# A change to a kernel

A Trainium2 kernel in raw Bass. Each change is traced through the code before it is run; then its result is given, and at the end why.

## The inputs

From the reference program:

~~~python
kernel_name = 'mk_conv_preact_d2_conv_nchw512_r2_324dd7'
~~~

The reference program's inputs, by name, type and shape:

~~~text
x: float32 [4, 256, 32, 32]
L0_conv_h_qkv_w: float32 [256, 384]
L0_conv_h_proj_w: float32 [128, 128]
L0_conv_h_proj_b: float32 [128]
L0_conv_l_q_w: float32 [256, 128]
L0_conv_l_kv_w: float32 [256, 256]
L0_conv_l_proj_w: float32 [128, 128]
L0_conv_l_proj_b: float32 [128]
L1_conv_weight: float32 [256, 256, 3, 3]
L1_conv_bias: float32 [256]
L1_conv_mask_weight: float32 [256]
L1_conv_filter: float32 [256, 1]
~~~

## The kernel

This version passes the check below. Parts that the changes do not touch are left out, as marked.

~~~python
from contextlib import ExitStack
import concourse.bass as bass
from concourse import mybir
F32 = mybir.dt.float32
F32R = mybir.dt.float32r
I32 = mybir.dt.int32
ALU = mybir.AluOpType
ACT = mybir.ActivationFunctionType
AX_X = mybir.AxisListType.X
P = 128
B, C, H, W = 4, 256, 32, 32
KT = C // P
HW = H * W
WS = 2
NW = WS * WS
HG, WG = H // WS, W // WS
G = HG * WG
HALF = 512
HEADS, HD = 4, 32
SCALE = HD ** -0.5
MT = G // P
LT = HEADS * MT
SC = 3 * HD
SM = SC + 2
NB = HW // P
TAPS = 9
POS = 4
ROWS = 3
WT = W // 2
RING = 3
GROUP = 8
EPS = 1e-5
ROUND = 12582912.0
MAGIC = 0x5F3759DF
IX_SUM = float(W * H * (H + 1) // 2)
LIN = 2.0 / (H - 1)
C_ID, C_GRP, C_HEAD, C_ONE = 0, P, 2 * P, 2 * P + HD
C_IX = C_ONE + HD
C_POS = C_IX + H
C_ALL = C_POS + H
SEL_COLS = NW * P
WQ, WK, WV, WLQ, WLK, WLV = (P * i for i in range(6))
WCOLS = 6 * P
LA_SLOT = (0, 1, 2, 0, 1, 2, 0, 1)
ST_SLOT = (0, 1, 0, 1, 1, 0, 2, 1)
PB_SLOT = (0, 1, 0, 2)
V_SUM, V_DIFF, V_LEFT, V_RIGHT = range(POS)
EVENTS = KT * POS
POS_MM = KT * ROWS * 3
OUT_MM = POS * POS_MM
CONV_MM = KT * OUT_MM
ROW_ORDER = ((0, -1, 1), (-1, 1, 0))
RAW_TAPS = TAPS * C
EARLY = 8
REST = (4, 3, 5, 3, 4, 8)
FRONT = (0, 0, 0, 0, 8, 5, 5, 5, 5, 5, 6, 10, 23)
WARM = (5, 0, 0, 0, 0, 0, 6, 1, 2, 4, 4)
N_GN, N_MASK, N_SOFT, N_POOL, N_BLOCKS, N_FOLD = 20, 17, 7, 4, 3, 4
GN_SENT, SOFT_READ = 4, 2
def wait_count(eng, sem, n):
    if not (isinstance(n, int) and n <= 0):
        eng.wait_ge(sem, n)
class Chain:
    def __init__(self, eng, sem, length, image):
        self.eng, self.sem, self.base, self.length, self.n = eng, sem, image * length, length, 0
    def __call__(self, ins):
        self.n += 1
        ins.then_inc(self.sem, 1)
        if self.n < self.length:
            self.eng.wait_ge(self.sem, self.base + self.n)
def build(nc, x, wqkv, whp, wlp, bh, bl, cw, cb, mw, filt, consts, selectors, out):
    with ExitStack() as ctx:
        def sb(name, shape, dt=F32):
            return ctx.enter_context(nc.sbuf_tensor(name, shape, dt))
        def sem(name):
            return ctx.enter_context(nc.semaphore(name))
# ... lines 77 to 87 left out
        xn = sb("xn", [P, KT, HW])
        p_w = sb("p_w", [P, HW], F32R)
        pool_hi, pool_lo = [p_w[:, i * KT * G:(i + 1) * KT * G].rearrange("p (k g) -> p k g", k=KT) for i in range(2)]
        q_w = sb("q_w", [P, HW])
        k_w = sb("k_w", [P, HW])
        v_w = sb("v_w", [P, HW])
        qs = sb("qs", [P, HEADS, HW], F32R)
        ks = sb("ks", [P, HEADS, G], F32R)
        lv = sb("lv", [P, MT, P])
        probs_at = nc.sbuf_base
        probs = sb("probs", [P, LT, HW])
        qk = probs[:, LT - NW:LT, :]
        xn_hi, xn_lo = [nc.alloc_sbuf_tensor_at(name, [P, KT, HW], F32R, offset=probs_at + (LT - NW + i * KT) * HW * 4)
                        for i, name in enumerate(("xn_hi", "xn_lo"))]
        pv = (q_w[:], k_w[:], xn[:, 0], xn[:, 1])
        lq_hi, lq_lo = probs[:, 0].bitcast(F32R), probs[:, 1]
        lk_hi, lk_lo = probs[:, 2, 0:G].bitcast(F32R), probs[:, 2, G:2 * G]
        lm_hi, lm_lo = probs[0:NB * HEADS, 3, 0:P].bitcast(F32R), probs[0:NB * HEADS, 3, P:2 * P]
        raw = probs[:, 2:4].rearrange("p a b -> p (a b)")
        raw_w = raw[:, 0:KT * WCOLS].rearrange("p (k n) -> p k n", k=KT)
        raw_sel = raw[:, KT * WCOLS:KT * WCOLS + SEL_COLS]
        s_soft = k_w[:].rearrange("p (n j r) -> p n j r", n=NB, j=NW)
        s_exp, s_hi = s_soft[:, :, :, 0:HEADS], s_soft[:, :, :, HEADS:2 * HEADS]
        s_max = sb("s_max", [P, NB, HEADS])
        s_den = sb("s_den", [P, NB, HEADS])
        l_max = sb("l_max", [P, P])
# ... lines 114 to 127 left out
        cps = ctx.enter_context(nc.psum_tensor("cps", [P, 2, HALF], F32))
        slot = [ctx.enter_context(nc.psum_tensor(f"slot{i}", [P, 2, HALF], F32)) for i in range(3)]
# ... lines 130 to 137 left out
        ones = sem("ones")
        gn_c = [sem("gn1_c"), sem("gn2_c")]
        gn_pe = [sem("gn1_pe"), sem("gn2_pe")]
        mask_c, soft_c, pool_c = sem("mask_c"), sem("soft_c"), sem("pool_c")
        xhi_ready, xn_ready = sem("xhi_ready"), sem("xn_ready")
        xlo_ready = sem("xlo_ready")
        proj_pe = sem("proj_pe")
        qkv_sb = sem("qkv_sb")
        lq_act, lq_dve = sem("lq_act"), sem("lq_dve")
        lk_act, lk_dve = sem("lk_act"), sem("lk_dve")
        stacked, max_stacked = sem("stacked"), sem("max_stacked")
        prod_ready = sem("prod_ready")
        ssum_pe, ssum_sb = sem("ssum_pe"), sem("ssum_sb")
        stok_pe, sexp = sem("stok_pe"), sem("sexp")
        pt_pe, pt_act = sem("pt_pe"), sem("pt_act")
        la_pe, la_max = sem("la_pe"), sem("la_max")
        lmt_pe, lm_dve = sem("lmt_pe"), sem("lm_dve")
        pb_pe, pv_ready = sem("pb_pe"), sem("pv_ready")
        pv_pool, pv_dve = sem("pv_pool"), sem("pv_dve")
        st_pe, st_exp = sem("st_pe"), sem("st_exp")
# ... lines 158 to 164 left out
        block = ctx.enter_context(nc.Block())
        def img(b, k, lo=0, n=HW):
            at = (b % RING) * KT * HW + k * HW + lo
            return xy[:, at:at + n]
        def run(step):
            for b in range(B):
                step(b, b == 0, b == B - 1)
        @block.sync
        def _(sp):
            def load(b):
                for k in range(KT):
                    sp.dma_start(img(b, k), x[b, k]).then_inc(x_in[b] if b else x_in[0][k], 16)
            load(0)
            sp.dma_start(cst[:], consts).then_inc(cst_in, 16)
            for c0, src in zip((WQ, WLQ, WLK), wqkv):
                for k in range(KT):
                    sp.dma_start(raw_w[:, k, c0:c0 + src.shape[2]], src[k]).then_inc(w_in, 16)
            for dst, src in ((raw_sel, selectors), (w_out[:, 0], whp), (w_out[:, 1], wlp), (bias[:, 0:1], bh),
                             (bias[:, 1:2], bl), (cbias[:], cb), (mwf[:, 0], mw), (mwf[:, 1], filt)):
                sp.dma_start(dst, src).then_inc(c_in, 16)
            def store(b, o):
                sp.wait_ge(conv_out, b * EVENTS + (o + 1) * POS)
                sp.dma_start(out[b, o], img(b, o)).then_inc(out_done, 16)
            def stack(b):
                def rows(to, part, parts):
                    sp.dma_start(to[HD * part:HD * (part + 1)].bitcast(F32), parts.bitcast(F32)).then_inc(stacked, 16)
                sp.wait_ge(lq_act, b + 1)
                rows(qs, 0, lq_hi)
                rows(qs, 2, lq_hi)
                sp.wait_ge(lq_dve, b + 1)
                rows(qs, 1, lq_lo)
                sp.wait_ge(lk_act, b * 2 + 1)
                rows(ks, 0, lk_hi)
                rows(ks, 1, lk_hi)
                sp.wait_ge(lk_dve, b + 1)
                rows(ks, 2, lk_lo)
            def stack_maxima(b):
                sp.wait_ge(lm_dve, (b + 1) * 2)
                for i, t in enumerate((lm_hi, lm_lo)):
                    sp.dma_start(qs[SC + i:SC + i + 1].bitcast(F32), t.bitcast(F32)).then_inc(max_stacked, 16)
            def step(b, first, last):
                if not first:
                    store(b - 1, 0)
                if not last:
                    stack(b + 1)
                    stack_maxima(b + 1)
                if not first:
                    store(b - 1, 1)
                if b + RING - 1 < B and not first:
                    sp.wait_ge(out_done, b * KT * 16)
                    load(b + RING - 1)
            for k in range(KT):
                sp.dma_start(raw_cw[:, k].rearrange("p r d c -> p (r d c)"), cw[k]).then_inc(cw_in, 16)
            stack(0)
            load(1)
            load(2)
            stack_maxima(0)
            run(step)
            for o in range(KT):
                store(B - 1, o)
            sp.wait_ge(out_done, B * KT * 16)
        CONST_LOADS = 8 * 16
        STACK, MAX_STACK = 6 * 16, 2 * 16
        @block.gpsimd
        def _(pool):
            def mask_sum(b, pooled):
                pool.wait_ge(mask_c, (b + 1) * N_MASK)
                pool.wait_ge(pool_c, pooled * N_POOL)
                for k in range(KT):
                    nc.gpsimd.tensor_tensor(mask[:, k].rearrange("p (h w) -> p h w", h=H),
# ... lines 235 to 237 left out
            def products(b):
                for j in range(NW):
                    nc.gpsimd.tensor_tensor(
                        qk[:, j].rearrange("p (n w) -> p n w", n=NW),
                        q_w[:].rearrange("p (n w) -> p n w", n=NW),
                        k_w[:, j * G:(j + 1) * G].unsqueeze(1).to_broadcast([P, NW, G]),
                        ALU.mult).then_inc(prod_ready, 1)
            def conv_weights(k):
                pool.wait_ge(cw_in, KT * 16)
                taps = raw_cw[:, k].rearrange("p r d c -> p d r c")
                done = k * 10
                def link(ins, wait):
                    ins.then_inc(cw_split, 1)
                    if wait:
                        pool.wait_ge(cw_split, done + wait)
                def high(pos, tap):
                    return nc.gpsimd.tensor_scalar(cw_hi[:, k, pos], taps[:, tap], 1.0, 0.0, ALU.mult, ALU.add)
# ... lines 255 to 267 left out
                link(high(V_DIFF, 0), 10)
                for pos, tap in ((V_SUM, 2), (V_DIFF, 0)):
                    low(pos, tap).then_inc(cw_ready, 1)
            def step(b, first, last):
                pool.wait_ge(proj_pe, b * 5 + 5)
                pool.wait_ge(qkv_sb, b * 3 + 2)
                wait_count(pool, mask_c, b * N_MASK)
                products(b)
                if first:
                    conv_weights(1)
                else:
                    mask_sum(b - 1, b + 1)
                pool.wait_ge(pv_ready, b * NW + 2)
                nc.gpsimd.tensor_tensor(pv[0], pv[0], pv[1], ALU.add).then_inc(pv_pool, 1)
            nc.gpsimd.memset(l_max[:], 0.0).then_inc(zeroed, 1)
            pool.wait_ge(w_split, 1)
            nc.gpsimd.tensor_tensor(w_lo[:], raw_w, w_hi[:].bitcast(F32), ALU.subtract).then_inc(w_split, 1)
            pool.wait_ge(w_split, 2)
            pool.wait_ge(pool_c, N_POOL)
            conv_weights(0)
            run(step)
            mask_sum(B - 1, B)
        @block.scalar
        def _(act):
# ... lines 292 to 298 left out
            def normalise_first():
                act.wait_ge(gn_c[0], N_GN)
                for k in range(KT):
                    scaled(0, k, xn_hi).then_inc(xhi_ready, 1)
            def normalise(b):
                act.wait_ge(gn_c[0], (b + 1) * N_GN)
                act.wait_ge(xlo_ready, b * KT)
                act.wait_ge(pool_c, b * N_POOL)
# ... lines 307 to 310 left out
                for k in range(KT):
                    act.wait_ge(xn_ready, b * KT + k + 1)
                    nc.scalar.copy(xn_hi[:, k], xn[:, k]).then_inc(xhi_ready, 1)
            def projections(b, first):
                wait_count(act, lpv_pe, b)
                act.wait_ge(proj_pe, b * 5 + 1)
                nc.scalar.copy(lq_hi, flat[0]).then_inc(lq_act, 1)
                act.wait_ge(proj_pe, b * 5 + 2)
                nc.scalar.copy(lk_hi, slot[1][:, 0, 0:G]).then_inc(lk_act, 1)
                nc.scalar.activation(lv[:].rearrange("p a b -> p (a b)"), slot[1][:, 1, 0:MT * P], ACT.Copy,
                                     scale=1.0 / NW).then_inc(lk_act, 1)
                wait_count(act, y_ready, b * KT)
                for i, (src, dst) in enumerate(((flat[2], q_w), (flat[0], k_w), (flat_cps if first else flat[1], v_w))):
                    act.wait_ge(proj_pe, b * 5 + i + 3)
                    nc.scalar.copy(dst[:], src).then_inc(qkv_sb, 1)
            def normalise_y(b, normalised):
                act.wait_ge(gn_c[1], (b + 1) * N_GN)
                act.wait_ge(xlo_ready, normalised * KT)
                act.wait_ge(pool_c, normalised * N_POOL)
                for k in range(KT):
                    nc.scalar.activation(xn[:, k], img(b, k), ACT.Identity, bias=gn[1][:, 6, k:k + 1],
                                         scale=gn[1][:, 5, k:k + 1]).then_inc(yn_ready, 1)
            def rectify(b, k):
                act.wait_ge(masked, b * KT + k + 1)
# ... lines 335 to 337 left out
                for k in range(KT):
                    act.wait_ge(v_f32, b * POS + phase * KT + k + 1)
                    nc.scalar.copy(v_hi[:, k, 2 * phase:2 * phase + 2].rearrange("p a b -> p (a b)"),
                                   mask[:, k]).then_inc(v_act, 1)
            def exp_scores(b, tiles):
                for i in tiles:
                    act.wait_ge(st_pe, b * LT + i + 1)
                    nc.scalar.activation(probs[:, i], flat[ST_SLOT[i]], ACT.Exp, scale=SCALE / NW)\
                        .then_inc(st_exp, 1)
            def step(b, first, last):
                if first:
                    act.wait_ge(w_in, 3 * KT * 16)
                    nc.scalar.copy(w_hi[:], raw_w).then_inc(w_split, 1)
                    normalise_first()
                projections(b, first)
                if not first:
                    normalise_y(b - 1, b + 1)
                    rectify(b - 1, 0)
                act.wait_ge(ssum_pe, b + 1)
                nc.scalar.copy(q_w[:], flat_cps if first else flat[0]).then_inc(ssum_sb, 1)
                if not first:
                    rectify(b - 1, 1)
                act.wait_ge(soft_c, b * N_SOFT + SOFT_READ)
                nc.scalar.activation(s_exp, s_exp, ACT.Exp, scale=SCALE).then_inc(sexp, 1)
                if not first:
                    conv_high(b - 1, 0)
                exp_scores(b, range(2))
                if not first:
                    conv_high(b - 1, 1)
                exp_scores(b, range(2, LT - NW))
                act.wait_ge(pt_pe, b + 1)
                nc.scalar.copy(p_w[:], flat[2]).then_inc(pt_act, 1)
                exp_scores(b, range(LT - NW, LT))
                if not last:
                    normalise(b + 1)
# ... lines 373 to 379 left out
        def _(dve):
# ... lines 381 to 424 left out
            def pooling(b):
                link = Chain(dve, pool_c, N_POOL, b)
                link(nc.vector.tensor_tensor(pool_t, xn[:, :, 0:2 * G], xn[:, :, 2 * G:4 * G], ALU.add))
                link(nc.vector.tensor_tensor(pool_s, pool_t[:, :, 0:G], pool_t[:, :, G:2 * G], ALU.add))
                link(nc.vector.tensor_copy(pool_hi[:], pool_s))
                link(nc.vector.tensor_tensor(pool_lo[:], pool_s, pool_hi[:].bitcast(F32), ALU.subtract))
# ... lines 431 to 444 left out
            def mask_parts(b):
                link = Chain(dve, mask_c, N_MASK, b)
                link.n = 1
                dve.wait_ge(mask_c, b * N_MASK + 1)
                g = gn[1]
                both = [t[:].rearrange("p k s n -> p (k s) n") for t in (rc, rw)]
                m4 = mu[:].rearrange("p k s -> p (k s)")
                link(nc.vector.tensor_tensor(both[1], both[0],
                                             cst[:, C_IX:C_IX + H].unsqueeze(1).to_broadcast([P, 2 * KT, H]), ALU.mult))
                link(nc.vector.tensor_reduce(m4, both[1], AX_X, ALU.add))
                link(nc.vector.tensor_tensor(sx[:, 0], mv[1][:, :, 0], g[:, 0], ALU.subtract))
                link(nc.vector.scalar_tensor_tensor(sx[:, 0], sx[:, 0], float(HW), g[:, 5], ALU.mult, ALU.mult))
                link(nc.vector.tensor_scalar(sx[:, 0], sx[:, 0], 1e-9, None, ALU.max))
                link(nc.vector.reciprocal(sx[:, 1], sx[:, 0]))
                link(nc.vector.tensor_tensor(sx[:, 1], sx[:, 1], g[:, 5], ALU.mult))
                link(nc.vector.scalar_tensor_tensor(mu[:], g[:, 0].unsqueeze(2).to_broadcast([P, KT, 2]), -IX_SUM,
                                                    mu[:], ALU.mult, ALU.add))
                link(nc.vector.tensor_tensor(mu[:], mu[:], sx[:, 1].unsqueeze(2).to_broadcast([P, KT, 2]), ALU.mult))
                link(nc.vector.tensor_scalar(m4, m4, 1.0, float(H), ALU.max, ALU.min))
                link(nc.vector.tensor_scalar(m4, m4, ROUND, -ROUND, ALU.add, ALU.add))
                link(nc.vector.tensor_scalar(m4, m4, LIN, -1.0 - LIN, ALU.mult, ALU.add))
                link(nc.vector.tensor_tensor(both[0], cst[:, C_POS:C_POS + H].unsqueeze(1).to_broadcast([P, 2 * KT, H]),
                                             m4.unsqueeze(2).to_broadcast([P, 2 * KT, H]), ALU.subtract))
                link(nc.vector.scalar_tensor_tensor(both[1], both[0], -1.0, both[0], ALU.mult, ALU.max))
                link(nc.vector.tensor_tensor(rw[:].rearrange("p k s n -> p k (s n)"),
                                             rw[:].rearrange("p k s n -> p k (s n)"),
                                             mwf[:, 2].unsqueeze(2).to_broadcast([P, KT, 2 * H]), ALU.mult))
                link(nc.vector.tensor_scalar(rw[:, :, 0], rw[:, :, 0], 1.0, None, ALU.add))
                assert link.n == N_MASK
# ... lines 474 to 494 left out
            def conv_low(b, k, phase):
                dve.wait_ge(v_act, b * POS + phase * KT + k + 1)
                part = slice(2 * phase, 2 * phase + 2)
                nc.vector.tensor_tensor(v_lo[:, k, part].rearrange("p a b -> p (a b)"), mask[:, k],
                                        v_hi[:, k, part].rearrange("p a b -> p (a b)").bitcast(F32),
                                        ALU.subtract).then_inc(v_dve, 1)
            def query_lo(b):
                dve.wait_ge(lq_act, b + 1)
                nc.vector.tensor_tensor(lq_lo, flat[0], lq_hi.bitcast(F32), ALU.subtract).then_inc(lq_dve, 1)
            def key_lo(b):
                dve.wait_ge(lk_act, b * 2 + 2)
                nc.vector.tensor_tensor(lk_lo, slot[1][:, 0, 0:G], lk_hi.bitcast(F32), ALU.subtract).then_inc(lk_dve, 1)
            def maxima(b, blocks):
                for n in blocks:
                    dve.wait_ge(la_pe, b * NB + n + 1)
                    nc.vector.tensor_reduce(l_max[:, bass.ds(n, HEADS, step=NB)],
                                            flat[LA_SLOT[n]].rearrange("p (h m) -> p h m", h=HEADS), AX_X, ALU.max,
                                            negate=True).then_inc(la_max, 1)
            def maxima_parts(b):
                dve.wait_ge(lmt_pe, b + 1)
                rows = slot[2][0:NB * HEADS, 0, 0:P]
                nc.vector.tensor_copy(lm_hi, rows).then_inc(lm_dve, 1)
                dve.wait_ge(lm_dve, b * 2 + 1)
                nc.vector.tensor_tensor(lm_lo, rows, lm_hi.bitcast(F32), ALU.subtract).then_inc(lm_dve, 1)
            def window_softmax(b):
                link = Chain(dve, soft_c, N_SOFT, b)
# ... lines 521 to 553 left out
            def carry():
                nc.vector.memset(idle[:], 0.0)
            def masks(b, meanwhile=lambda: None, afterwards=lambda: None):
                dve.wait_ge(y_ready, (b + 1) * KT)
                carry()
# ... lines 559 to 565 left out
            def front(b, older=None, first=False):
                def older_result(e):
                    if older is not None:
                        conv_result(older, (POS + e,))
                query_lo(b)
                key_lo(b)
                if not first:
                    masks(b - 1)
                    mask_parts(b - 1)
                maxima(b, range(6))
                older_result(V_SUM)
                maxima(b, range(6, NB))
                maxima_parts(b)
                older_result(V_DIFF)
                if not first:
                    for k in range(KT):
                        masked_image(b - 1, k)
                    conv_tiles(b - 1, 0, 0)
                window_softmax(b)
                if not first:
# ... lines 586 to 593 left out
                if not first:
                    for k in range(KT):
                        conv_low(b - 1, k, 1)
            def step(b, first, last):
                late = b + 1 == RING
                stats = Statistics(b + 1, 0)
                def next_statistics():
                    if not last:
                        dve.wait_ge(x_in[b + 1], KT * 16)
                        stats.of_channels()
                if not late:
                    next_statistics()
                for j in range(NW):
                    if j == 2:
                        if not first:
                            conv_result(b - 1, (V_SUM,))
                        if late:
                            next_statistics()
                        if not last:
                            stats.of_groups()
                    dve.wait_ge(pb_pe, b * NW + j + 1)
                    nc.vector.tensor_tensor(
                        pv[j].rearrange("p (n w) -> p n w", n=NW),
                        flat[PB_SLOT[j]].rearrange("p (n w) -> p n w", n=NW),
                        v_w[:, j * G:(j + 1) * G].unsqueeze(1).to_broadcast([P, NW, G]),
                        ALU.mult).then_inc(pv_ready, 1)
                dve.wait_ge(pv_ready, (b + 1) * NW)
                nc.vector.tensor_tensor(pv[2], pv[2], pv[3], ALU.add).then_inc(pv_dve, 1)
                dve.wait_ge(pv_dve, b * 2 + 1)
                dve.wait_ge(pv_pool, b + 1)
                nc.vector.tensor_tensor(q_w[:], pv[0], pv[2], ALU.add).then_inc(pv_dve, 1)
                if not last:
                    stats.scale_and_bias()
                if not first:
                    conv_result(b - 1, (V_DIFF,))
                link = Chain(dve, blocks_c, N_BLOCKS, b)
                blocks = v_w[:].rearrange("p (n c) -> p n c", c=HD)
                inv = s_den[:].rearrange("p n h -> p (n h)")
                for half in range(2):
                    h = slice(half * HALF, (half + 1) * HALF)
                    dve.wait_ge(lden_pe, b * 2 + half + 1)
                    ins = nc.vector.transpose(v_w[:, h], flat[2][:, h])
                link(ins)
                link(nc.vector.reciprocal(inv, blocks[:, :, 0]))
                link(nc.vector.transpose(blocks, inv.unsqueeze(2).to_broadcast([P, HW // HD, HD])))
                residual(b, 0, 1)
                dve.wait_ge(blocks_c, (b + 1) * N_BLOCKS)
                dve.wait_ge(lpv_pe, b + 1)
                nc.vector.tensor_tensor(k_w[:], flat[0], v_w[:], ALU.mult).then_inc(lnorm, 1)
                if not last:
                    split_input(b + 1)
                residual(b, 1, 2)
                if not last:
                    pooling(b + 1)
                if not first:
                    conv_result(b - 1, (V_LEFT, V_RIGHT))
                if last:
                    masks(b, lambda: conv_result(b - 1, (POS + V_SUM,)), lambda: conv_result(b - 1, (POS + V_DIFF,)))
                else:
                    front(b + 1, None if first else b - 1)
# ... lines 654 to 656 left out
            stats.scale_and_bias()
            dve.wait_ge(gn_c[0], N_GN)
            for k in range(KT):
                src = img(0, k).rearrange("p (hg a wg b) -> p a b hg wg", hg=HG, a=WS, wg=WG, b=WS)
                dst = xn[:, k].rearrange("p (a b hg wg) -> p a b hg wg", a=WS, b=WS, hg=HG)
                for a in range(WS):
                    ins = nc.vector.tensor_scalar(dst[:, a], src[:, a], gn[0][:, 5, k:k + 1], gn[0][:, 6, k:k + 1],
                                                  ALU.mult, ALU.add)
                ins.then_inc(xn_ready, 1)
                split_input(0, (k,))
            pooling(0)
            dve.wait_ge(c_in, CONST_LOADS)
            nc.vector.tensor_copy(sel[:].rearrange("p a b -> p (a b)"), raw_sel).then_inc(w_ready, 1)
            nc.vector.memset(ks[SC:SM].bitcast(F32), 1.0).then_inc(ones, 1)
            nc.vector.scalar_tensor_tensor(mwf[:, 2], mwf[:, 1], 1.0, mwf[:, 0], ALU.is_equal,
                                           ALU.mult).then_inc(w_ready, 1)
            dve.wait_ge(w_ready, 2)
            nc.vector.tensor_scalar(mwf[:, 2], mwf[:, 2], -1.0, None, ALU.mult).then_inc(w_ready, 1)
            dve.wait_ge(w_ready, 3)
            front(0, first=True)
# ... lines 677 to 691 left out
        def _(pe):
            def mm(dst, lhsT, rhs, start, stop):
                return nc.tensor.matmul(dst, lhsT, rhs, start=start, stop=stop)
            def split_mm(dst, lhsT, rhs, start=True, stop=True):
                mm(dst, lhsT[0], rhs[0], start, False)
                mm(dst, lhsT[0], rhs[1], False, False)
                return mm(dst, lhsT[1], rhs[0], False, stop)
            def halves(i):
                return slice(i * HALF, (i + 1) * HALF)
            class Convolution:
                def __init__(self, b, at=0):
                    self.b, self.at = b, at
                def more(self, n):
                    b = self.b
                    for i in range(self.at, min(self.at + n, CONV_MM)):
                        o, m = divmod(i, OUT_MM)
                        pos, m = divmod(m, POS_MM)
                        k, m = divmod(m, POS_MM // KT)
                        row, part = divmod(m, 3)
                        dy = ROW_ORDER[k][row]
                        begin, end = m == 0 and k == 0, m == POS_MM // KT - 1 and k == KT - 1
                        if m == 0 and o == 0 and pos in (V_SUM, V_LEFT):
                            pe.wait_ge(v_act, b * POS + pos + k + 1)
                            pe.wait_ge(v_dve, b * POS + pos + k + 1)
                        if begin:
                            wait_count(pe, conv_out, b * EVENTS + o * POS + pos - 1)
                        y0, y1 = max(0, -dy), min(H, H - dy)
                        ins = nc.tensor.matmul(cps[:, pos % 2, y0 * WT:y1 * WT],
                                               (cw_hi, cw_hi, cw_lo)[part][:, k, pos, dy + 1, o * P:(o + 1) * P],
                                               (v_hi, v_lo, v_hi)[part][:, k, pos, (y0 + dy) * WT:(y1 + dy) * WT],
                                               start=begin and pos < 2, stop=end, skip_group_check=pos >= 2)
                        if end:
                            ins.then_inc(conv_pe, 1)
                    self.at += n
            def keep_warm(n):
                for _ in range(n):
                    mm(cps[:, 0, 0:C_ALL], cst[:, C_ID:C_ID + P], cst[:, 0:C_ALL], True, True)
            class NoConvolution:
                at = 0
                def more(self, n):
                    pass
            def group_means(b, i):
                pe.wait_ge(gn_c[i], b * N_GN + GN_SENT)
                mm(slot[2][:, 0, 0:2 * KT], cst[:, C_GRP:C_GRP + P], mv[i][:].rearrange("p k s -> p (k s)"),
                   True, True).then_inc(gn_pe[i], 1)
            def project(to, c0, tile_ready=lambda k: None):
                for k in range(KT):
                    tile_ready(k)
                    for i in range(2):
                        last = split_mm(to[:, i], (w_hi[:, k, c0:c0 + P], w_lo[:, k, c0:c0 + P]),
                                        (xn_hi[:, k, halves(i)], xn_lo[:, k, halves(i)]), k == 0, k == KT - 1)
                last.then_inc(proj_pe, 1)
            def pooled_scores(b, i):
                h, t = divmod(i, MT)
                for half in range(2):
                    last = mm(slot[ST_SLOT[i]][:, half], ks[0:SM, h, t * P:(t + 1) * P], qs[0:SM, h, halves(half)],
                              True, True)
                last.then_inc(st_pe, 1)
            def by_head(s, lhsT, ready):
                for half in range(2):
                    for t in range(MT):
                        for h in range(HEADS):
                            last = mm(slot[s][HD * h:HD * (h + 1), half], lhsT(t, h), probs[:, h * MT + t, halves(half)],
                                      t == 0, t == MT - 1)
                    if ready is lden_pe or half == 1:
                        last.then_inc(ready, 1)
            def window_scores(b, to):
                for j in range(NW):
                    pe.wait_ge(prod_ready, b * NW + j + 1)
                    for half in range(2):
                        ins = mm(to[HD * j:HD * (j + 1), half], cst[:, C_HEAD:C_HEAD + HD], qk[:, j, halves(half)],
                                 True, True)
                ins.then_inc(ssum_pe, 1)
            def front(b, conv, first=False):
                starting = not first and isinstance(conv, NoConvolution)
# ... lines 767 to 778 left out
                for t in range(MT):
                    m = slice(t * P, (t + 1) * P)
                    for k in range(KT):
                        ins = split_mm(slot[1][:, 1, m], (pool_hi[:, k, m], pool_lo[:, k, m]),
                                       (w_hi[:, k, WLV:WLV + P], w_lo[:, k, WLV:WLV + P]), k == 0, k == KT - 1)
                ins.then_inc(proj_pe, 1)
                if not first:
                    pe.wait_ge(y_ready, b * KT)
                project(slot[2], WQ)
                pe.wait_ge(lq_dve, b + 1)
                project(slot[0], WK)
                conv.more(FRONT[0])
                if not first:
                    pe.wait_ge(qkv_sb, b * 3 + 1)
                    group_means(b - 1, 1)
                    pe.wait_ge(lk_act, (b + 1) * 2)
                    pe.wait_ge(lk_dve, b + 1)
                    project(slot[1], WV)
                conv.more(FRONT[1])
                for n in range(NB):
                    if n == 0:
                        pe.wait_ge(stacked, (b + 1) * STACK)
                        pe.wait_ge(qkv_sb, b * 3 + 2)
                    elif n == 1:
                        if first:
                            pe.wait_ge(lk_act, 2)
                            pe.wait_ge(lk_dve, 1)
                        else:
                            pe.wait_ge(qkv_sb, b * 3 + 3)
                    elif n == 2:
                        if not first:
                            pe.wait_ge(gn_c[1], (b - 1) * N_GN + GN_SENT + 1)
                    else:
                        pe.wait_ge(la_max, b * NB + n - 2)
                    for h in range(HEADS):
                        ins = mm(flat[LA_SLOT[n]][:, h * G:(h + 1) * G], qs[0:SC, h, n * P:(n + 1) * P], ks[0:SC, h],
                                 True, True)
                    ins.then_inc(la_pe, 1)
                    if first and n == 2:
                        project(cps, WV)
                    conv.more(FRONT[2 + n])
                    if starting:
                        keep_warm(WARM[1 + n])
                if first:
                    pe.wait_ge(qkv_sb, 3)
                    window_scores(b, cps)
                pe.wait_ge(la_max, (b + 1) * NB)
                if first:
                    pe.wait_ge(zeroed, 1)
                nc.tensor.transpose(slot[2][:, 0, 0:P], l_max[:], cst[:, C_ID:C_ID + P]).then_inc(lmt_pe, 1)
                conv.more(FRONT[10])
                if not first:
# ... lines 831 to 834 left out
                for n in range(NB):
                    ins = nc.tensor.transpose(slot[2][:, n // 4, (n % 4) * P:(n % 4 + 1) * P],
                                              q_w[:, n * P:(n + 1) * P], cst[:, C_ID:C_ID + P])
                ins.then_inc(stok_pe, 1)
                if first:
                    pe.wait_ge(ones, 1)
                pe.wait_ge(max_stacked, (b + 1) * MAX_STACK)
                for i in range(2):
                    pooled_scores(b, i)
                conv.more(FRONT[12])
                if not first:
                    Convolution(b - 1).more(EARLY)
            def rest(b, first, last):
                conv = NoConvolution() if first else Convolution(b - 1, EARLY)
                conv.more(REST[0])
                for i in range(2, LT - NW):
                    pe.wait_ge(st_exp, b * LT + i - 1)
                    pooled_scores(b, i)
                    conv.more(REST[1])
                pe.wait_ge(soft_c, (b + 1) * N_SOFT)
                for n in range(NB):
                    ins = nc.tensor.transpose(slot[2][:, n // 4, (n % 4) * P:(n % 4 + 1) * P],
                                              s_soft[:, n].rearrange("p j h -> p (j h)"), cst[:, C_ID:C_ID + P])
                ins.then_inc(pt_pe, 1)
                conv.more(REST[2])
                pe.wait_ge(pt_act, b + 1)
                for j in range(NW):
                    if j < 2:
                        pe.wait_ge(st_exp, b * LT + j + 3)
                    elif j == 2:
                        if not last:
                            group_means(b + 1, 0)
                        pe.wait_ge(pv_ready, b * NW + 1)
                    elif not last:
                        pe.wait_ge(gn_c[0], (b + 1) * N_GN + GN_SENT + 1)
                    for half in range(2):
                        ins = mm(slot[PB_SLOT[j]][:, half], sel[:, j], p_w[:, halves(half)], True, True)
                    ins.then_inc(pb_pe, 1)
                    conv.more(REST[3])
                for i in range(LT - NW, LT):
                    if i < LT - 1:
                        pe.wait_ge(pv_ready, b * NW + i - 2)
                    else:
                        pe.wait_ge(st_exp, b * LT + 5)
                    pooled_scores(b, i)
                    conv.more(REST[4])
                pe.wait_ge(st_exp, (b + 1) * LT)
                by_head(2, lambda t, h: cst[:, C_ONE:C_ONE + HD], lden_pe)
                pe.wait_ge(pv_dve, (b + 1) * 2)
                for half in range(2):
                    ins = mm(slot[1][:, half], w_out[:, 0], q_w[:, halves(half)], True, True)
                ins.then_inc(out_pe, 1)
                by_head(0, lambda t, h: lv[:, t, HD * h:HD * (h + 1)], lpv_pe)
                conv.more(REST[5])
                if first:
                    keep_warm(WARM[9])
                pe.wait_ge(lnorm, b + 1)
                for half in range(2):
                    ins = mm(slot[2][:, half], w_out[:, 1], k_w[:, halves(half)], True, True)
                ins.then_inc(out_pe, 1)
                conv.more(OUT_MM - conv.at)
                return conv
            def step(b, first, last):
                conv = rest(b, first, last)
                if first:
                    pe.wait_ge(cw_ready, 2 * KT)
                if not last:
                    front(b + 1, conv)
                else:
                    conv.more(POS_MM)
                    pe.wait_ge(y_ready, B * KT)
                    group_means(b, 1)
                    conv.more(OUT_MM)
# ... lines 908 to 910 left out
            pe.wait_ge(w_split, 2)
            pe.wait_ge(gn_c[0], N_GN)
            front(0, NoConvolution(), first=True)
            run(step)
# ... lines 915 to 925 left out
        for part in range(2):
# ... lines 927 to 930 left out
def kernel(x, L0_conv_h_qkv_w, L0_conv_h_proj_w, L0_conv_h_proj_b, L0_conv_l_q_w, L0_conv_l_kv_w, L0_conv_l_proj_w,
           L0_conv_l_proj_b, L1_conv_weight, L1_conv_bias, L1_conv_mask_weight, L1_conv_filter):
    import numpy as np
    import concourse.bacc as bacc
    from concourse.bass_utils import run_bass_kernel_spmd
    tiles = lambda a: np.ascontiguousarray(np.asarray(a).reshape(KT, P, -1))
    mixed = lambda a: np.asarray(a).reshape(C, HEADS, HD).transpose(0, 2, 1).reshape(C, P)
    cols = lambda a: np.ascontiguousarray(np.asarray(a).reshape(-1, P).T)
    arrays = {
        "x": np.ascontiguousarray(np.asarray(x).reshape(B, KT, P, HW)),
        "h_qkv": tiles(L0_conv_h_qkv_w), "l_q": tiles(mixed(L0_conv_l_q_w)),
        "l_kv": tiles(np.concatenate([mixed(L0_conv_l_kv_w[:, :P]), L0_conv_l_kv_w[:, P:]], 1)),
        "h_proj": np.ascontiguousarray(L0_conv_h_proj_w), "l_proj": np.ascontiguousarray(L0_conv_l_proj_w),
        "h_bias": cols(L0_conv_h_proj_b), "l_bias": cols(L0_conv_l_proj_b),
        "conv_w": tiles(np.asarray(L1_conv_weight).reshape(C, C, TAPS).transpose(1, 2, 0)),
        "conv_b": cols(L1_conv_bias), "mask_w": cols(L1_conv_mask_weight), "filt": cols(L1_conv_filter),
        "consts": constants()[0], "selectors": constants()[1],
    }
    nc = bacc.Bacc("TRN2", target_bir_lowering=False, num_devices=1)
    t = {n: nc.dram_tensor(n, a.shape, F32, kind="ExternalInput").ap() for n, a in arrays.items()}
    out = nc.dram_tensor("out", (B, KT, P, HW), F32, kind="ExternalOutput").ap()
# ... lines 952 to 956 left out
~~~

## The check

Each version is built for the chip and then run in the instruction-level simulator with its race detector on. The run must end, and the outputs must be finite and agree with the reference within bounds. A version can fail by a data race, a semaphore race, a deadlock, NaN or inf, wrong values, a read of memory that it has not written, or a refusal by the build. The simulator fills memory that was never written with NaN and refuses most reads of bytes that still belong to an earlier tile.

## Change 1, to the kernel above

~~~diff
--- before.py
+++ after.py
@@ -20,8 +20,6 @@
 SCALE = HD ** -0.5
 MT = G // P
 LT = HEADS * MT
-SC = 3 * HD
-SM = SC + 2
 NB = HW // P
 TAPS = 9
 POS = 4
@@ -42,7 +40,7 @@
 WQ, WK, WV, WLQ, WLK, WLV = (P * i for i in range(6))
 WCOLS = 6 * P
 LA_SLOT = (0, 1, 2, 0, 1, 2, 0, 1)
-ST_SLOT = (0, 1, 0, 1, 1, 0, 2, 1)
+ST_SLOT = ((0, 1), (0, 1), (1, 0), (2, 1))
 PB_SLOT = (0, 1, 0, 2)
 V_SUM, V_DIFF, V_LEFT, V_RIGHT = range(POS)
 EVENTS = KT * POS
@@ -91,8 +89,10 @@
         q_w = sb("q_w", [P, HW])
         k_w = sb("k_w", [P, HW])
         v_w = sb("v_w", [P, HW])
-        qs = sb("qs", [P, HEADS, HW], F32R)
-        ks = sb("ks", [P, HEADS, G], F32R)
+        lq_hi, lq_lo = sb("lq_hi", [P, HW], F32R), sb("lq_lo", [P, HW], F32R)
+        lk_hi, lk_lo = sb("lk_hi", [P, G], F32R), sb("lk_lo", [P, G], F32R)
+        top = sb("top", [P, HW], F32R)
+        one = sb("one", [P, P], F32R)
         lv = sb("lv", [P, MT, P])
         probs_at = nc.sbuf_base
         probs = sb("probs", [P, LT, HW])
@@ -100,8 +100,6 @@
         xn_hi, xn_lo = [nc.alloc_sbuf_tensor_at(name, [P, KT, HW], F32R, offset=probs_at + (LT - NW + i * KT) * HW * 4)
                         for i, name in enumerate(("xn_hi", "xn_lo"))]
         pv = (q_w[:], k_w[:], xn[:, 0], xn[:, 1])
-        lq_hi, lq_lo = probs[:, 0].bitcast(F32R), probs[:, 1]
-        lk_hi, lk_lo = probs[:, 2, 0:G].bitcast(F32R), probs[:, 2, G:2 * G]
         lm_hi, lm_lo = probs[0:NB * HEADS, 3, 0:P].bitcast(F32R), probs[0:NB * HEADS, 3, P:2 * P]
         raw = probs[:, 2:4].rearrange("p a b -> p (a b)")
         raw_w = raw[:, 0:KT * WCOLS].rearrange("p (k n) -> p k n", k=KT)
@@ -145,7 +143,7 @@
         qkv_sb = sem("qkv_sb")
         lq_act, lq_dve = sem("lq_act"), sem("lq_dve")
         lk_act, lk_dve = sem("lk_act"), sem("lk_dve")
-        stacked, max_stacked = sem("stacked"), sem("max_stacked")
+        max_stacked = sem("max_stacked")
         prod_ready = sem("prod_ready")
         ssum_pe, ssum_sb = sem("ssum_pe"), sem("ssum_sb")
         stok_pe, sexp = sem("stok_pe"), sem("sexp")
@@ -185,28 +183,14 @@
             def store(b, o):
                 sp.wait_ge(conv_out, b * EVENTS + (o + 1) * POS)
                 sp.dma_start(out[b, o], img(b, o)).then_inc(out_done, 16)
-            def stack(b):
-                def rows(to, part, parts):
-                    sp.dma_start(to[HD * part:HD * (part + 1)].bitcast(F32), parts.bitcast(F32)).then_inc(stacked, 16)
-                sp.wait_ge(lq_act, b + 1)
-                rows(qs, 0, lq_hi)
-                rows(qs, 2, lq_hi)
-                sp.wait_ge(lq_dve, b + 1)
-                rows(qs, 1, lq_lo)
-                sp.wait_ge(lk_act, b * 2 + 1)
-                rows(ks, 0, lk_hi)
-                rows(ks, 1, lk_hi)
-                sp.wait_ge(lk_dve, b + 1)
-                rows(ks, 2, lk_lo)
             def stack_maxima(b):
                 sp.wait_ge(lm_dve, (b + 1) * 2)
                 for i, t in enumerate((lm_hi, lm_lo)):
-                    sp.dma_start(qs[SC + i:SC + i + 1].bitcast(F32), t.bitcast(F32)).then_inc(max_stacked, 16)
+                    sp.dma_start(top[i:P:HD].bitcast(F32), t.bitcast(F32)).then_inc(max_stacked, 16)
             def step(b, first, last):
                 if not first:
                     store(b - 1, 0)
                 if not last:
-                    stack(b + 1)
                     stack_maxima(b + 1)
                 if not first:
                     store(b - 1, 1)
@@ -215,7 +199,6 @@
                     load(b + RING - 1)
             for k in range(KT):
                 sp.dma_start(raw_cw[:, k].rearrange("p r d c -> p (r d c)"), cw[k]).then_inc(cw_in, 16)
-            stack(0)
             load(1)
             load(2)
             stack_maxima(0)
@@ -224,7 +207,7 @@
                 store(B - 1, o)
             sp.wait_ge(out_done, B * KT * 16)
         CONST_LOADS = 8 * 16
-        STACK, MAX_STACK = 6 * 16, 2 * 16
+        MAX_STACK = 2 * 16
         @block.gpsimd
         def _(pool):
             def mask_sum(b, pooled):
@@ -271,7 +254,7 @@
             def step(b, first, last):
                 pool.wait_ge(proj_pe, b * 5 + 5)
                 pool.wait_ge(qkv_sb, b * 3 + 2)
-                wait_count(pool, mask_c, b * N_MASK)
+                wait_count(pool, gn_c[1], b * N_GN)
                 products(b)
                 if first:
                     conv_weights(1)
@@ -314,9 +297,9 @@
             def projections(b, first):
                 wait_count(act, lpv_pe, b)
                 act.wait_ge(proj_pe, b * 5 + 1)
-                nc.scalar.copy(lq_hi, flat[0]).then_inc(lq_act, 1)
+                nc.scalar.copy(lq_hi[:], flat[0]).then_inc(lq_act, 1)
                 act.wait_ge(proj_pe, b * 5 + 2)
-                nc.scalar.copy(lk_hi, slot[1][:, 0, 0:G]).then_inc(lk_act, 1)
+                nc.scalar.copy(lk_hi[:], slot[1][:, 0, 0:G]).then_inc(lk_act, 1)
                 nc.scalar.activation(lv[:].rearrange("p a b -> p (a b)"), slot[1][:, 1, 0:MT * P], ACT.Copy,
                                      scale=1.0 / NW).then_inc(lk_act, 1)
                 wait_count(act, y_ready, b * KT)
@@ -341,9 +324,12 @@
                                    mask[:, k]).then_inc(v_act, 1)
             def exp_scores(b, tiles):
                 for i in tiles:
+                    part, pair = divmod(i, 2)
+                    t, half = divmod(part, 2)
                     act.wait_ge(st_pe, b * LT + i + 1)
-                    nc.scalar.activation(probs[:, i], flat[ST_SLOT[i]], ACT.Exp, scale=SCALE / NW)\
-                        .then_inc(st_exp, 1)
+                    nc.scalar.activation(probs[:, pair * 2 * MT + t:pair * 2 * MT + t + MT + 1:MT,
+                                               half * HALF:(half + 1) * HALF],
+                                         slot[ST_SLOT[part][pair]][:], ACT.Exp, scale=SCALE / NW).then_inc(st_exp, 1)
             def step(b, first, last):
                 if first:
                     act.wait_ge(w_in, 3 * KT * 16)
@@ -500,10 +486,10 @@
                                         ALU.subtract).then_inc(v_dve, 1)
             def query_lo(b):
                 dve.wait_ge(lq_act, b + 1)
-                nc.vector.tensor_tensor(lq_lo, flat[0], lq_hi.bitcast(F32), ALU.subtract).then_inc(lq_dve, 1)
+                nc.vector.tensor_tensor(lq_lo[:], flat[0], lq_hi[:].bitcast(F32), ALU.subtract).then_inc(lq_dve, 1)
             def key_lo(b):
                 dve.wait_ge(lk_act, b * 2 + 2)
-                nc.vector.tensor_tensor(lk_lo, slot[1][:, 0, 0:G], lk_hi.bitcast(F32), ALU.subtract).then_inc(lk_dve, 1)
+                nc.vector.tensor_tensor(lk_lo[:], slot[1][:, 0, 0:G], lk_hi[:].bitcast(F32), ALU.subtract).then_inc(lk_dve, 1)
             def maxima(b, blocks):
                 for n in blocks:
                     dve.wait_ge(la_pe, b * NB + n + 1)
@@ -571,11 +557,12 @@
                 key_lo(b)
                 if not first:
                     masks(b - 1)
-                    mask_parts(b - 1)
                 maxima(b, range(6))
                 older_result(V_SUM)
                 maxima(b, range(6, NB))
                 maxima_parts(b)
+                if not first:
+                    mask_parts(b - 1)
                 older_result(V_DIFF)
                 if not first:
                     for k in range(KT):
@@ -667,7 +654,7 @@
             pooling(0)
             dve.wait_ge(c_in, CONST_LOADS)
             nc.vector.tensor_copy(sel[:].rearrange("p a b -> p (a b)"), raw_sel).then_inc(w_ready, 1)
-            nc.vector.memset(ks[SC:SM].bitcast(F32), 1.0).then_inc(ones, 1)
+            nc.vector.memset(one[:].bitcast(F32), 1.0).then_inc(ones, 1)
             nc.vector.scalar_tensor_tensor(mwf[:, 2], mwf[:, 1], 1.0, mwf[:, 0], ALU.is_equal,
                                            ALU.mult).then_inc(w_ready, 1)
             dve.wait_ge(w_ready, 2)
@@ -741,12 +728,35 @@
                         last = split_mm(to[:, i], (w_hi[:, k, c0:c0 + P], w_lo[:, k, c0:c0 + P]),
                                         (xn_hi[:, k, halves(i)], xn_lo[:, k, halves(i)]), k == 0, k == KT - 1)
                 last.then_inc(proj_pe, 1)
-            def pooled_scores(b, i):
-                h, t = divmod(i, MT)
-                for half in range(2):
-                    last = mm(slot[ST_SLOT[i]][:, half], ks[0:SM, h, t * P:(t + 1) * P], qs[0:SM, h, halves(half)],
-                              True, True)
-                last.then_inc(st_pe, 1)
+            def rows_of(h):
+                return slice(HD * h, HD * (h + 1))
+            def pooled_scores(b, part):
+                t, half = divmod(part, 2)
+                m, q = slice(t * P, (t + 1) * P), halves(half)
+                for step in range(4):
+                    for h in range(HEADS):
+                        r = rows_of(h)
+                        to = slot[ST_SLOT[part][h // 2]][:, h % 2]
+                        if step < 3:
+                            ins = mm(to, (lk_hi, lk_hi, lk_lo)[step][r, m], (lq_hi, lq_lo, lq_hi)[step][r, q],
+                                     step == 0, False)
+                        else:
+                            r = slice(HD * h, HD * h + 2)
+                            ins = mm(to, one[r], top[r, q], False, True)
+                            if h % 2:
+                                ins.then_inc(st_pe, 1)
+            def largest_scores(b, n):
+                for rnd in range(2):
+                    for step in range(3):
+                        for i in range(HEADS):
+                            block, bank = n + i // 2, i % 2
+                            h = 2 * bank + (i // 2 + rnd) % 2
+                            r = rows_of(h)
+                            ins = mm(flat[LA_SLOT[block]][:, h * G:(h + 1) * G],
+                                     (lq_hi, lq_lo, lq_hi)[step][r, block * P:(block + 1) * P],
+                                     (lk_hi, lk_hi, lk_lo)[step][r], step == 0, step == 2)
+                            if rnd and step == 2 and bank:
+                                ins.then_inc(la_pe, 1)
             def by_head(s, lhsT, ready):
                 for half in range(2):
                     for t in range(MT):
@@ -795,28 +805,23 @@
                     pe.wait_ge(lk_dve, b + 1)
                     project(slot[1], WV)
                 conv.more(FRONT[1])
-                for n in range(NB):
+                for n in range(0, NB, 2):
                     if n == 0:
-                        pe.wait_ge(stacked, (b + 1) * STACK)
-                        pe.wait_ge(qkv_sb, b * 3 + 2)
-                    elif n == 1:
                         if first:
+                            pe.wait_ge(qkv_sb, 2)
                             pe.wait_ge(lk_act, 2)
                             pe.wait_ge(lk_dve, 1)
                         else:
                             pe.wait_ge(qkv_sb, b * 3 + 3)
-                    elif n == 2:
-                        if not first:
+                    else:
+                        pe.wait_ge(la_max, b * NB + n - 1)
+                        if n == 2 and not first:
                             pe.wait_ge(gn_c[1], (b - 1) * N_GN + GN_SENT + 1)
-                    else:
-                        pe.wait_ge(la_max, b * NB + n - 2)
-                    for h in range(HEADS):
-                        ins = mm(flat[LA_SLOT[n]][:, h * G:(h + 1) * G], qs[0:SC, h, n * P:(n + 1) * P], ks[0:SC, h],
-                                 True, True)
-                    ins.then_inc(la_pe, 1)
+                    largest_scores(b, n)
                     if first and n == 2:
                         project(cps, WV)
                     conv.more(FRONT[2 + n])
+                    conv.more(FRONT[3 + n])
                     if starting:
                         keep_warm(WARM[1 + n])
                 if first:
@@ -839,18 +844,16 @@
                 if first:
                     pe.wait_ge(ones, 1)
                 pe.wait_ge(max_stacked, (b + 1) * MAX_STACK)
-                for i in range(2):
-                    pooled_scores(b, i)
+                pooled_scores(b, 0)
                 conv.more(FRONT[12])
                 if not first:
                     Convolution(b - 1).more(EARLY)
             def rest(b, first, last):
                 conv = NoConvolution() if first else Convolution(b - 1, EARLY)
                 conv.more(REST[0])
-                for i in range(2, LT - NW):
-                    pe.wait_ge(st_exp, b * LT + i - 1)
-                    pooled_scores(b, i)
-                    conv.more(REST[1])
+                pe.wait_ge(st_exp, b * LT + 2)
+                pooled_scores(b, 1)
+                conv.more(2 * REST[1])
                 pe.wait_ge(soft_c, (b + 1) * N_SOFT)
                 for n in range(NB):
                     ins = nc.tensor.transpose(slot[2][:, n // 4, (n % 4) * P:(n % 4 + 1) * P],
@@ -871,13 +874,11 @@
                         ins = mm(slot[PB_SLOT[j]][:, half], sel[:, j], p_w[:, halves(half)], True, True)
                     ins.then_inc(pb_pe, 1)
                     conv.more(REST[3])
-                for i in range(LT - NW, LT):
-                    if i < LT - 1:
-                        pe.wait_ge(pv_ready, b * NW + i - 2)
-                    else:
-                        pe.wait_ge(st_exp, b * LT + 5)
-                    pooled_scores(b, i)
-                    conv.more(REST[4])
+                for part in range(2, NW):
+                    pe.wait_ge(pv_ready, b * NW + part + 1)
+                    pe.wait_ge(st_exp, b * LT + part + 2)
+                    pooled_scores(b, part)
+                    conv.more(2 * REST[4])
                 pe.wait_ge(st_exp, (b + 1) * LT)
                 by_head(2, lambda t, h: cst[:, C_ONE:C_ONE + HD], lden_pe)
                 pe.wait_ge(pv_dve, (b + 1) * 2)
@@ -934,12 +935,10 @@
     import concourse.bacc as bacc
     from concourse.bass_utils import run_bass_kernel_spmd
     tiles = lambda a: np.ascontiguousarray(np.asarray(a).reshape(KT, P, -1))
-    mixed = lambda a: np.asarray(a).reshape(C, HEADS, HD).transpose(0, 2, 1).reshape(C, P)
     cols = lambda a: np.ascontiguousarray(np.asarray(a).reshape(-1, P).T)
     arrays = {
         "x": np.ascontiguousarray(np.asarray(x).reshape(B, KT, P, HW)),
-        "h_qkv": tiles(L0_conv_h_qkv_w), "l_q": tiles(mixed(L0_conv_l_q_w)),
-        "l_kv": tiles(np.concatenate([mixed(L0_conv_l_kv_w[:, :P]), L0_conv_l_kv_w[:, P:]], 1)),
+        "h_qkv": tiles(L0_conv_h_qkv_w), "l_q": tiles(L0_conv_l_q_w), "l_kv": tiles(L0_conv_l_kv_w),
         "h_proj": np.ascontiguousarray(L0_conv_h_proj_w), "l_proj": np.ascontiguousarray(L0_conv_l_proj_w),
         "h_bias": cols(L0_conv_h_proj_b), "l_bias": cols(L0_conv_l_proj_b),
         "conv_w": tiles(np.asarray(L1_conv_weight).reshape(C, C, TAPS).transpose(1, 2, 0)),
~~~

### Trace

1. Hunks in order.
   - SC and SM go.
   - ST_SLOT becomes four pairs of slots.
   - qs and ks are replaced by lq_hi/lq_lo, lk_hi/lk_lo, `top` and `one`. The old aliases in probs[0..2] go.
   - Semaphore `stacked` and `stack()` go. `stack_maxima` writes `top[i:P:HD]`.
   - Pool's wait before `products` moves from mask_c to gn_c[1].
   - `exp_scores` writes two heads by half the queries.
   - `mask_parts` moves after `maxima_parts`. The memset of ones goes to `one`.
   - `pooled_scores` and `largest_scores` become K=32 row-tiled groups. The waits of front and rest change.
   - The host drops `mixed`.

2. Space: qs (16 KiB) and ks (4 KiB) leave; 4+4+1+1+4+0.5 = 14.5 KiB arrives. It shrinks.

3. Layout. Does head h sit in `rows_of(h)`? Without `mixed`, column h*32+d is head h, dim d, in both q and k. The three products hi·hi, hi·lo, lo·hi equal the old 96-row contraction. Values agree.

4. Maxima rows. l_max column is h*8+n, so row h*8+n of the transpose flattens to (h, n, q): 4×1024 elements. `top[i:P:HD]` is partitions i, 32+i, 64+i, 96+i by 1024. Head h lands on partition 32h+i. The partition step is in dim 0, as the Trainium skill's DMA page requires. Step 3 reads rows 32h and 32h+1 only, both written; `one` is filled whole, and PE waits on `ones`. The source and destination shapes differed before too, with equal counts.

5. Producers of lq/lk, which `stacked` used to cover. PE waits `lq_dve >= b+1` before `project(slot[0], WK)`. First trip: `lk_act 2`, `lk_dve 1` at n=0. Later trips: `lk_act (b+1)*2` and `lk_dve b+1` before WV. Each lo part follows its hi part. All four are ordered before `largest_scores`.

6. Overwrites at b+1. ACT waits `lpv_pe >= b` in `projections`, and that matmul is later on PE than every pooled score of the previous image; the TensorE page says matmuls complete in order. The lo writes follow through lq_act and lk_act. `top` is rewritten after lm_dve, which follows lmt_pe, again after the old readers.

7. `largest_scores(b, 0)`. Round 0: (block 0, bank 0, h0), (0, 1, h2), (1, 0, h1), (1, 1, h3). Round 1: h1, h3, h0, h2. Columns h*256 lie in bank h//2. Each bank has one open group at a time, and a later start clears bits, not the finished columns. Can two row tiles write one bank together? Round 1's h1 on block 0 bank 0 needs row group 1, last used by i=2 of round 0, issued after i=0. In-order completion puts i=0's end before that one's. Closed on the pages' ordering.

8. la_pe: increments at i=1 and i=3 of round 1, step 2, so 2 per call, 8 in all. At i=1 both banks of block n are complete. DVE's `n+1` waits match.

9. Slot reuse. LA_SLOT 0,1,2,0,1,2,0,1. n=0 needs slots 0 and 1: first trip waits qkv_sb 2 (k_w read of slot 0) and lk_act/lk_dve (slot 1); others wait b*3+3. n=2 (slots 2, 0) waits la_max 1, block 0 read, plus the gn_c wait for slot 2. n=4 (1, 2) waits 3: blocks 1, 2 read. n=6 (0, 1) waits 5: blocks 3, 4 read. Correct.

10. `pooled_scores`: heads 0..3 go to four distinct banks, each served only by row group h, with K=2 in the same group at step 3. st_pe rises at h=1 and h=3, so exp i = 2*part+pair. Eight per image equals LT.

11. `exp_scores` indices: pair 0, t 0 gives 0,2; pair 1, t 1 gives 5,7; `h*MT+t` agrees, and shapes are [P,2,512] on both sides. Probs 4 and 6 are now written in part 0, over qk and xn_hi/xn_lo. Is qk still being read? ACT waits `ssum_pe >= b+1`, which follows the window matmuls; the projections are earlier on PE. Probs 0 and 2 on the first image lie over raw_w, read before w_split 2. lm_hi in probs[3] is written at i=4, after max_stacked. Closed.

12. Slots in rest. Part 1 (0,1) waits st_exp+2, both tiles read. j=0 slot 0 waits +3 and j=1 slot 1 waits +4: the exps of part 1 in that order. Part 2 (1,0) waits pv_ready+3, so PB tiles 0..2 are read, and st_exp+4. Part 3 (2,1) waits pv_ready+4 and st_exp+5, freeing slot 2 and slot 1. by_head waits all 8.

13. Deadlock on later images. PE's convolution stands at 72; FRONT sums to 72. After n=2 it is at 85, after n=4 at 95, so the older V_SUM (90) is there when DVE has done maxima 0..5. n=6 waits la_max 5, done before that result. It reaches 105, then 111 after FRONT[10], so V_DIFF (108) is ready. The start at 108 waits conv_out for V_SUM only. The moved `mask_parts` follows maxima_parts, whose lmt_pe comes at once after la_max 8. Pool's `mask_sum` waits mask_c itself after products. SP's `stack_maxima` waits only lm_dve beyond earlier stores. No cycle.

14. Pool's weaker wait. What did mask_c guard for `products`? They read q_w and k_w and write qk. The printed `mask_parts` touches rc, rw, mu, sx, gn, mv, cst and mwf, none printed as aliasing qk. gn_c[1] at b*20 is the end of a chain that ACT also waits for. Declarations and masks are partly left out, so no more can be shown. mask_sum keeps `(b + 1) * N_MASK`.

15. Legality: f32r operands on both sides, base partitions 0/32/64/96, which the TensorE page lists as row tiles; lq_lo and lk_lo are written as F32R. N is 256 or 512, within a bank. In the loop, keep_warm indices reach 7 of 11.

16. Nothing found fails. The riskiest access is the early exp write into probs[4] and [6], closed by `act.wait_ge(ssum_pe, b + 1)`; next is the row-tile rotation in `largest_scores`. The forecast is a pass, with residual doubt on the left-out mask scratch and row-tile checks.

Verdict before the run: it passes the check (chance of passing: 79 in 100).

### Result

The version failed with a data race.

~~~text
PsumBankConflict: PSUM bank conflict (core 0): PE WRITE(slot0) and the earlier PE WRITE(slot0) both use PSUM bank 2, partitions 0-31, and nothing orders them: the earlier instruction is PE instruction #69 and engine PE is only synchronized with PE instructions through #60. PSUM collision: two Tensor Engine matmuls from different row tiles (stationary operands at SBUF partitions 0 and 32, tiling mode 32x128) write the same PSUM bank quadrant (partitions 0-127 and 0-127) without ordering. The PE array runs different row tiles of one tiling mode concurrently; on trn2 this is NRT error 1004 (PSUM_COLLISION) at 4 or more fp32 columns per matmul and silently wrong sums at 1-2 columns.
Prior Instruction I-1667 :  PE Matmult out=[dt.float32@slot0_set:[[1024, 128], [1, 256]]] in=[dt.float32r@lk_lo_set:[[256, 32], [1, 256]], dt.float32r@lq_hi_set:[[1024, 32], [1, 128]]] start_tensor_calc=False stop_tensor_calc=True tile_size=(32, 128) tile_position=(0, 0) 
Current Instruction I-1671 :  PE Matmult out=[dt.float32@slot0_set+256:[[1024, 128], [1, 256]]] in=[dt.float32r@lk_hi_set+8192:[[256, 32], [1, 256]], dt.float32r@lq_hi_set+32768:[[1024, 32], [1, 128]]] start_tensor_calc=True stop_tensor_calc=False tile_size=(32, 128) tile_position=(32, 0) 
~~~

## Trying a fix

Both instructions in the message write `slot0`, bank 2. The earlier one, #69, is round 0, step 2, `i=0`: `lk_lo` with `lq_hi`, row tile (0, 0), head 0. The current one is round 1, step 0, `i=0`: head 1, row tile (32, 0), columns from 256. PE is synchronized only through #60. The new `h = 2 * bank + (i // 2 + rnd) % 2` moves each bank to another row tile between rounds, with no wait. Trace step 7 closed this by in-order completion, which does not stop different row tiles from writing concurrently. The repair is to make PE wait for round 0 before round 1. The boundary covers all four banks and every call. `pooled_scores` keeps one head per bank, and its changes of head across parts follow `st_exp` waits.

~~~diff
--- before.py
+++ after.py
@@ -145,4 +145,5 @@
         lk_act, lk_dve = sem("lk_act"), sem("lk_dve")
         max_stacked = sem("max_stacked")
+        la_round = sem("la_round")
         prod_ready = sem("prod_ready")
         ssum_pe, ssum_sb = sem("ssum_pe"), sem("ssum_sb")
@@ -748,4 +749,6 @@
             def largest_scores(b, n):
                 for rnd in range(2):
+                    if rnd:
+                        pe.wait_ge(la_round, b * (NB // 2) + n // 2 + 1)
                     for step in range(3):
                         for i in range(HEADS):
@@ -758,4 +761,6 @@
                             if rnd and step == 2 and bank:
                                 ins.then_inc(la_pe, 1)
+                            elif step == 2 and i == HEADS - 1:
+                                ins.then_inc(la_round, 1)
             def by_head(s, lhsT, ready):
                 for half in range(2):
~~~

The last matmul of round 0 raises `la_round`, and matmuls complete in order, so the wait covers all four banks. There are four calls per image, so the target `b * (NB // 2) + n // 2 + 1` is exact, and each increment is issued before its wait. The new semaphore replaces the removed `stacked`, and `la_pe` keeps its eight counts. The remaining risk is a later fault hidden by this early stop, chiefly Pool's weaker wait beside left-out scratch. Chance of passing: 84 in 100.

The patched version passed the check.

The pass confirms that one wait at the round boundary is enough, with the `la_pe` counts unchanged. The patched version was not run on a chip. The patch cures the fault and keeps the K=32 row tiles and their rotation. It gives up overlap across the boundary: the first matmul of round 1 also waits for the three banks that it does not write. The printed code shows no other place to mend.

## Why change 1 failed

The rule is on the Trainium skill's PSUM page: different row tiles may not access one PSUM bank at the same time, and software must synchronize them. Disjoint columns do not help. Before the change each matmul of the maxima took rows `0:SC` from partition 0, so all of them used a single row tile.

A chip is exposed: the same page measured error 1004 at 4 or more columns, and these matmuls write 256. Whether these two overlap there was not run; harm is likely.

The trace in hindsight. Step 7 asked the right question, "Can two row tiles write one bank together?", and then took ordered starts and ends for absence of overlap. The TensorE page has tiles of different row groups starting about 4 ns apart while they complete in order.

Step 16 named the rotation as a risk but left it closed. Step 10 had the sound test, one row group per bank; applied to step 7 it would have failed, which left a wait or separate banks to be supplied.

Step 11 has a harmless slip: `raw = probs[:, 2:4]` puts `raw_w` over probs 2 and the first half of probs 3, not over probs 0. The counts in steps 8, 9, 12 and 13 hold on recount.

To carry over. When a contraction is split into row tiles, list for each PSUM bank quadrant the operand start partitions that write it between two waits. Two different row tiles of one tiling mode there need ordering, such as a semaphore wait or an explicit drain, or else separate banks or quadrants; in-order completion and disjoint columns are no substitute.
